# A change to a kernel

A Trainium2 kernel in raw Bass. Each change is traced through the code before it is run; then its result is given, and at the end why.

## The inputs

From the reference program:

~~~python
kernel_name = 'mk_flamingo_gated_d1_seqx_r4_252ca5'
~~~

The reference program's inputs, by name, type and shape:

~~~text
x: float32 [16, 100, 512]
ctx_2048: float32 [16, 361, 512]
g_xattn: float32 [1]
g_ffn: float32 [1]
L0_xattn_Wq: float32 [512, 512]
L0_xattn_Wk: float32 [512, 512]
L0_xattn_Wv: float32 [512, 512]
L0_ffn_router_w: float32 [8, 512]
L0_ffn_w_gate_up: float32 [8, 512, 2048]
L0_ffn_w_down: float32 [8, 1024, 512]
L0_ffn_shared_gate_up: float32 [512, 2048]
L0_ffn_shared_down: float32 [1024, 512]
~~~

## The kernel

This version passes the check below. Parts that the changes do not touch are left out, as marked.

~~~python
from contextlib import ExitStack
from dataclasses import dataclass
import concourse.bass as bass
from concourse import mybir
F32 = mybir.dt.float32
F32R = mybir.dt.float32r
F16 = mybir.dt.float16
U16 = mybir.dt.uint16
I32 = mybir.dt.int32
U32 = mybir.dt.uint32
ALU = mybir.AluOpType
ACT = mybir.ActivationFunctionType
AX = mybir.AxisListType
MULT, ADD, SUB = ALU.mult, ALU.add, ALU.subtract
P = 128
LN_EPS = 1e-5
RMS_EPS = 1e-6
RSQRT_MAGIC = 0x5F3759DF
RSQRT_STEPS = 10
RMS_EVENTS = 1 + RSQRT_STEPS
HD = 16
GH = 4
HW = 2 * HD
UNITS = 5
BLOCKS = 5
LEAD = 15
KEYS, VALUES, QUERIES = "keys", "values", 3
WEIGHT_SLOTS = (-7, -3, -3, -2, -1, 2, 7, 8, 12, 13, 13, 13)
WARM_PRODUCTS = 13
@dataclass(frozen=True)
class Plan:
    tiles: tuple
    projections: tuple
    packs: tuple
    source_slots: tuple
    root_slots: tuple
    root_sums: tuple
    root_last: tuple
    scale_slots: tuple
    high_slots: tuple
    low_slots: tuple
    turn_slots: tuple
FIRST_PLAN = Plan(tiles=(0, 1, 3, 2),
                  projections=((VALUES, 0), (VALUES, 1), (KEYS, 0), (KEYS, 1), (KEYS, 3), (VALUES, 2), (KEYS, 2)),
                  packs=(0, 3, 1, 2), source_slots=(-7, -6, 10, 13), root_slots=(20, 27), root_sums=(slice(0, 3), slice(3, 4)),
                  root_last=(3, 2), scale_slots=(24, 27, 31, 25), high_slots=(24, 28, 32, 25),
                  low_slots=(26, 29, 33, 26), turn_slots=(26, 29, 33, 26))
LATER_PLAN = Plan(tiles=(3, 0, 1, 2),
                  projections=((KEYS, 3), (KEYS, 0), (VALUES, 0), (KEYS, 1), (VALUES, 1), (KEYS, 2), (VALUES, 2)),
                  packs=(3, 0, 1, 2), source_slots=(-4, -1, 6, 12), root_slots=(16, 25),
                  root_sums=(slice(0, 3), slice(3, 4)), root_last=(1, 2),
                  scale_slots=(19, 20, 27, 18), high_slots=(20, 23, 29, 19), low_slots=(22, 25, 31, 21),
                  turn_slots=(22, 25, 31, 21))
PV_SLOT = 2
OUT_TURN_SLOTS = (17, 27)
OUT_JOIN_SLOTS = (25, 33)
RING, MARGIN = 400, 16
BATCHES_SLOT = 4
X_TILE0 = 3
X_PARTS = ((0, 2), (2, 4), (4, 8), (8, 12), (12, 13))
X_SLOTS = (None, -2, 22, 46, 70)
EARLY = 2
ROUTE_START = (120, 240)
ROUTER_SLOT = 112
ROUTE_TURN = (18, 26, 42, 50)
ROUTE_NORMAL = (4, 5, 28, 29)
ROUTE_LOGITS, ROUTE_BACK, ROUTE_RANK = 66, 90, 98
ROUTE_GATED = (94, 95, 100, 101)
ROUTE_RELOAD = 124
FIRST_LOAD_SLOT = 343
FIRST_SLOTS = (347, 348, 353, 354)
FIRST_LOW_SLOTS = (348, 349, 356, 357)
FIRST_PRODUCT_SLOTS = (351, 355, 360)
FIRST_COPY_SLOTS = (361, 362, 364)
SECOND_PRODUCT_SLOTS = (365, 370)
NEXT_PRODUCT_SLOTS = (376, 381, 386)
DOWN_SLOT = 381
# ... lines 78 to 83 stand in the diff
KF = FQ // P
NT = 2
TR = 112
SLOTS = NT * TR
ROUTE_V = 19
ROUTE_STEPS = 15
class Waits:
    def __init__(self, engine):
        self.engine, self.seen = engine, {}
    def wait_ge(self, sem, value):
        if value > self.seen.get(sem.name, 0):
            self.engine.wait_ge(sem, value)
            self.seen[sem.name] = value
class Kernel:
    pass
def carver(arena):
    offset = 0
    def carve(rows, shape, dt):
        nonlocal offset
        count = 1
        for n in shape:
            count *= n
        words = -(-count * mybir.dt.size(dt) // 4)
        view = arena[0:rows, offset:offset + words]
        offset += words
        assert offset <= arena.shape[1]
        if dt != arena.dtype:
            view = view.bitcast(dt)[:, 0:count]
        if len(shape) == 1:
            return view
        names = " ".join("abcd"[:len(shape)])
        return view.rearrange(f"p ({names}) -> p {names}", **dict(zip("abcd", shape)))
    return carve
def lay_out(k, nc, stack):
    def sem(name):
        return stack.enter_context(nc.semaphore(name))
    def sb(name, shape, dt, scope=stack):
        return scope.enter_context(nc.sbuf_tensor(name, shape, dt))
    k.bank = [stack.enter_context(nc.psum_tensor(f"bank{i}", [P, 512], F32)) for i in range(4)]
    k.score_banks = stack.enter_context(nc.psum_tensor("score_banks", [P, 4, 512], F32))
    k.bank += [k.score_banks[:, i, :] for i in range(4)]
    N, B, D, KD, H = k.N, k.B, k.D, k.KD, k.H
    k.ident32 = sb("ident32", [P, P], F32)
    k.gates = sb("gates", [P, 2], F32)
    k.x_all = sb("x_all", [P, B, D], F32)
    k.ln_raw = sb("ln_raw", [N, B, 6], F32)
    k.ln_mv = sb("ln_mv", [N, B, 2], F32)
    k.ln_var = sb("ln_var", [N, B], F32)
    k.ln_rstd = sb("ln_rstd", [N, B], F32)
    k.ln_tmp = sb("ln_tmp", [N, B], F32)
    k.lx_raw = sb("lx_raw", [P, CT, 6], F32)
    k.lx_mv = sb("lx_mv", [P, k.NX, 2], F32)
    k.lx_var, k.lx_rstd, k.lx_tmp = (sb(f"lx_{n}", [P, k.NX], F32) for n in ("var", "rstd", "tmp"))
    k.list_ids = sb("list_ids", [P, k.E, NT], I32)
    xnT1 = sb("xnT1", [P, 2, KD, k.width[1]], F32R)
    k.first_query = [xnT1[:, x, :, 0:P] for x in range(2)]
    k.spill = [sb(f"spill_{p}", [P, KD, k.spilled], F32R) for p in ("hi", "lo")]
    lay_out_routing(k, sb)
    with ExitStack() as staged:
        k.w_stage = [sb(f"w_stage{i}", [P, KD, D], F32, staged) for i in range(2)]
    xnT0 = sb("xnT0", [P, 2, KD, k.width[0]], F32R)
    k.rows = [sb(f"rows{i}", [P, D], F32)[:] for i in range(2)]
    arena_r = sb("arena_f32r", [P, 2 * 3 * KD * D + 2 * 2 * KD * P + 32], F32R)
    arena = sb("arena_f32", [P, 2 * KD * k.M + (1 + k.NMT + 1) * D], F32)
    carve_r, carve = carver(arena_r), carver(arena)
    scope = ExitStack()
    with scope:
# ... lines 151 to 164 left out
        k.kT = [buf(f"kT{i}", [P, H // GH, k.NMT * P], F16) for i in range(2)]
        k.qT = buf("qT", [P, 2, H // GH, MARGIN + RING], F16)
        k.values = [buf(f"values{i}", [P, k.NMT, H, HD + 1], F32) for i in range(2)]
        k.probs = [buf(f"probs{i}", [P, GH, BLOCKS, N], F32) for i in range(2)]
        k.outT = buf("outT", [P, 2, GH, P], U16)
        k.outs = buf("outs", [P, 2, GH, P], U16)
# ... lines 171 to 196 left out
def lay_out_routing(k, sb):
# ... lines 198 to 207 left out
    k.counted = sb("counted", [N, 2, E], F16)
    k.chunk_count = sb("chunk_count", [N, E], F32)
    k.place = sb("place", [N, CT, E], F32)
    k.slot_f = sb("slot_f", [N, CT], F32)
    k.slot = sb("slot", [N, k.B], I32)
    k.token_id = sb("token_id", [N, k.B], I32)
    k.columns = sb("columns", [N, E], F32)
    k.list_base = sb("list_base", [N, E], F32)
    k.before = sb("before", [N, N], F16)
    k.ones16 = sb("ones16", [N, N], F16)
    k.sweep_edges = sb("sweep_edges", [1, k.MAX_SWEEPS], F32)
    k.sweeps_f = sb("sweeps_f", [1, 2], F32)
    k.sweeps = sb("sweeps", [1, 1], I32)
def lay_out_semaphores(k, sem):
    k.x_in = [sem(f"x_in{i}") for i in range(len(X_PARTS))]
    k.batches_in = [sem(f"batches_in{i}") for i in range(2)]
    k.ctx_in = [sem(f"ctx_in{i}") for i in ("_even", "_odd")]
    k.ctx_tile_in = [sem(f"ctx_tile_in{t}") for t in range(k.NMT)]
    k.weights_in = [sem(f"weights_in{i}") for i in range(2 * k.KD)]
    k.gates_in, k.router_in, k.lists_cleared, k.table_out, k.x2_out = (
        sem(n) for n in ("gates_in", "router_in", "lists_cleared", "table_out", "x2_out"))
    k.rows_out = [sem(f"rows_out{i}") for i in range(4)]
    k.x1_out, k.x1_back = ([sem(f"x1_{n}{c}") for c in range(k.NCH)] for n in ("out", "back"))
    k.gates_ready, k.ident32_made, k.constants_made = (
        sem(n) for n in ("gates_ready", "ident32_made", "constants_made"))
    k.w_high, k.w_low, k.rows_cleared = (sem(n) for n in ("w_high", "w_low", "rows_cleared"))
    k.ln_v, k.xn_made = (sem(n) for n in ("ln_v", "xn_made"))
    k.src_turned, k.src_high, k.src_low, k.projected = (
        sem(n) for n in ("src_turned", "src_high", "src_low", "projected"))
    k.v_copied, k.raw_copied, k.squared, k.summed = (
        sem(n) for n in ("v_copied", "raw_copied", "squared", "summed"))
    k.rms_v, k.scaled = (sem(n) for n in ("rms_v", "scaled"))
    k.pack_high, k.pack_low = (sem(n) for n in ("pack_high", "pack_low"))
    k.pack_turned = [sem(f"pack_turned{t}") for t in range(4)]
    k.scored, k.exped, k.weighted, k.outs_cleared, k.outs_taken, k.outs_joined, k.finish_v, k.x1_made = (
        sem(n) for n in ("scored", "exped", "weighted", "outs_cleared", "outs_taken", "outs_joined",
                         "finish_v", "x1_made"))
    k.outs_turned = sem("outs_turned")
    k.last_out_turned, k.inverted, k.outs_divided = (sem(n) for n in ("last_out_turned", "inverted", "outs_divided"))
    k.moe_constants, k.router_high, k.router_low = (
        sem(n) for n in ("moe_constants", "router_high", "router_low"))
    k.rt_normal, k.rt_turned, k.rt_high, k.rt_low, k.rt_small = (
        sem(n) for n in ("rt_normal", "rt_turned", "rt_high", "rt_low", "rt_small"))
    k.logits_made, k.logits_copied, k.logits_turned, k.gate_tanh, k.ranked, k.xs_made = (
        sem(n) for n in ("logits_made", "logits_copied", "logits_turned", "gate_tanh", "ranked", "xs_made"))
    k.counts_made, k.sweeps_v = (sem(n) for n in ("counts_made", "sweeps_v"))
    k.first_high, k.first_low, k.first_copied, k.spill_moved = (
        sem(n) for n in ("first_high", "first_low", "first_copied", "spill_moved"))
    k.shared_down, k.x2_made, k.y_cleared = (sem(n) for n in ("shared_down", "x2_made", "y_cleared"))
    k.first = sweep_semaphores(sem, "first", it0=16, u0=4)
    k.again = sweep_semaphores(sem, "again", it0=0, u0=0)
class Sweep:
    pass
def sweep_semaphores(sem, name, it0, u0):
    r = Sweep()
    r.name, r.it0, r.u0 = name, it0, u0
    r.w_in = [sem(f"{name}_w_in{i}") for i in range(4)]
    r.w_high, r.w_low = sem(f"{name}_w_high"), sem(f"{name}_w_low")
    r.gu, r.silu, r.mult = sem(f"{name}_gu"), sem(f"{name}_silu"), sem(f"{name}_mult")
    r.h_high, r.h_low, r.routed_down = (sem(f"{name}_{n}") for n in ("h_high", "h_low", "routed_down"))
    r.gate_copied, r.gate_summed = sem(f"{name}_gate_copied"), sem(f"{name}_gate_summed")
    r.ids_in = sem(f"{name}_ids_in")
    r.rows_in = [sem(f"{name}_rows_in{i}") for i in range(4)]
    r.xt_turned, r.xt_high, r.xt_low = (sem(f"{name}_{n}") for n in ("xt_turned", "xt_high", "xt_low"))
    r.residual_in = [sem(f"{name}_residual_in{i}") for i in range(NT)]
    r.y_added = sem(f"{name}_y_added")
# ... lines 274 to 280 stand in the diff
    return None if b in (4, 9, 13) else b - sum(b > skipped for skipped in (4, 9, 13))
def plan(b):
    return LATER_PLAN if b else FIRST_PLAN
def tiles_of(b):
    return [t for t in plan(b).tiles if t != QUERIES or query_tile(b) is not None]
def projections_of(b):
    return [(kind, t) for kind, t in plan(b).projections if t in tiles_of(b)]
def without_queries(b):
    return sum(query_tile(i) is None for i in range(b))
def tiles_to(b, t):
    order = plan(b).tiles
    return 4 * b - without_queries(b) + sum(order.index(i) <= order.index(t) for i in tiles_of(b))
def projections_to(b, kind, t):
    order = plan(b).projections
    return 7 * b - without_queries(b) + sum(order.index(i) <= order.index((kind, t)) for i in projections_of(b))
def packs_to(b, t):
    order = plan(b).packs
    return 4 * b - without_queries(b) + sum(order.index(i) <= order.index(t) for i in tiles_of(b))
def roots_to(b, g):
    return 2 * b + g + 1
def root_of(b, t):
    order = plan(b).tiles
    return min(g for g, last in enumerate(plan(b).root_last) if order.index(t) <= order.index(last))
def sums_at(t):
    return (1, 2, 3, 0)[t]
def source_slot(b, t):
    if t == 0 and query_tile(b) is None:
        t = QUERIES
    return plan(b).source_slots[plan(b).tiles.index(t)]
def ring_parts(k, i):
    first, end = P * i, min(P * i + P, k.T)
    edge = first // RING * RING + RING - first
    if first + edge >= end:
        return [(slice(0, end - first), place_of(first, end - first))]
    parts = [(slice(0, edge), place_of(first, edge))]
    for a, c in (((0, P),) if edge < 32 else ((32, 64), (64, P))):
        parts.append((slice(a, c), slice(MARGIN + a - edge, MARGIN + c - edge)))
    return parts
def place_of(token, count):
    return slice(MARGIN + token % RING, MARGIN + token % RING + count)
def queries_turned(k, i):
# ... lines 322 to 329 stand in the diff
    return (3, UNITS)[z]
def last_unit(t):
    return max(u for u in range(UNITS) for _, (_, t_) in blocks_of(u) if t_ == t)
def out_columns(k, g):
    place = g if g < GH else g - GH + 1
    return slice(k.N * place, k.N * place + k.N)
def scoring(k, s):
    return [(b, s - 24 * b) for b in range(k.B) if 0 <= s - 24 * b < 40]
def pv_slot(k, b, u):
    if b == k.B - 1:
        return 5 * u + 5
    return (3, 13, 13, 22, 22)[u]
def route_offsets(s):
    return [(c, s - ROUTE_START[c]) for c in range(EARLY)]
def unit_at(k, s):
    return (s // 24, s % 24 // 5) if 0 <= s < 24 * k.B and s % 24 % 5 == 0 else None
def turn_order(k):
    order = []
    for s in range(k.first_slot, k.last_slot):
        for b, j in preparing(k, s):
            order += [("src", b)] if QUERIES in tiles_of(b) and j == source_slot(b, QUERIES) else []
        for b, i in scoring(k, s):
            order += [("out", b, z) for z in range(2) if b == k.B - 1 and i == LAST_OUT_SLOTS[z]]
        for c, o in route_offsets(s):
            order += [("route", c, i) for i, at in enumerate((*ROUTE_TURN, ROUTE_LOGITS, ROUTE_BACK, ROUTE_RANK))
                      if o == at]
    return order, {name: n for n, name in enumerate(order)}
def product_slot(b, kind, t, m):
    i = plan(b).projections.index((kind, t))
    if b == 0 and i < 4:
        return (24 * (i // 2) + 6 * (m // 3) + 3 * (i % 2) + m % 3) * 24 // 84
    n = 12 * i + m
    return (n - 12) * 10 // 24 if n < 36 and query_tile(b) is None else n * 24 // 84
def taken_slot(b, kind, t):
    return product_slot(b, kind, t, 11) + 1
def pe_warm(k, PE, w):
    w.wait_ge(k.ident32_made, 2)
    for n in range(WARM_PRODUCTS):
        PE.matmul(k.bank[7][:, 0:P], k.ident32[:], k.ident32[:], start=True, stop=True)
def pe_attention(k):
    PE, w = k.PE, Waits(k.PE)
    pe_warm(k, PE, w)
    for s in range(k.first_slot, k.last_slot):
        if unit_at(k, s + 1):
            pe_scores(k, PE, w, s + 1)
        for b, j in preparing(k, s):
            if QUERIES in tiles_of(b) and j == source_slot(b, QUERIES):
                pe_turn_source(k, PE, w, b)
            for kind, t in projections_of(b):
                for m in range(12):
                    if j == product_slot(b, kind, t, m):
                        pe_project(k, PE, w, b, kind, t, m)
        for b, i in scoring(k, s):
            for z in range(2):
                if b == k.B - 1 and i == LAST_OUT_SLOTS[z]:
                    pe_turn_outputs(k, PE, w, b, z)
            for u in range(UNITS):
                if i == pv_slot(k, b, u):
                    pe_weighted_values(k, PE, w, b, u)
        for c, o in route_offsets(s):
            for j in range(CT):
                if o == ROUTE_TURN[j]:
                    pe_route_turn(k, PE, w, c, j)
            if o == ROUTE_LOGITS:
                pe_route_logits(k, PE, w, c)
# ... lines 395 to 407 left out
        if s == NEXT_PRODUCT_SLOTS[2]:
            pe_gate_up(k, k.first, PE, w, 1, 0, 0, 1, k.xnT[1], k.width[1])
    return w
def wait_turn_bank(k, w, name):
    place = k.turn_place[name]
    if place:
        kind, *at = k.turn_names[place - 1]
        if kind == "src":
            w.wait_ge(k.src_low, tiles_to(at[0], QUERIES))
        elif kind == "out":
            w.wait_ge(k.finish_v, 2 * at[1] + 2)
        else:
            wait_route_taken(k, w, *at)
def pe_turn_source(k, PE, w, b):
    w.wait_ge(k.ident32_made, 2)
    w.wait_ge(k.xn_made, query_tile(b) + 1)
    wait_turn_bank(k, w, ("src", b))
    bank, rows, xn = k.bank[0], k.rows_of(k.NMT, b), x_tile(k, b)
    for j in range(k.KD):
        turned = PE.transpose(bank[:, P * j:P * j + rows], xn[:, P * j:P * j + P], k.ident32[0:rows, 0:rows])
    turned.then_inc(k.src_turned, 1)
def pe_project(k, PE, w, b, kind, t, m):
    rows, j, (a, c) = k.rows_of(t, b), m // 3, PAIR[m % 3]
    place = projections_to(b, kind, t) - 1
    bank = projection_bank(k, b, kind, t)
    which = 2 if t == QUERIES else 0 if kind == VALUES else 1
    weight = k.wqT[c][:, j] if t == QUERIES else k.wkvT[c][:, j, 1 - which, :]
    w.wait_ge(k.w_low, k.KD * which + j + 1)
    if m == 0:
        w.wait_ge(k.src_low, tiles_to(b, t))
        if place >= 5:
            b_, kind_, t_ = k.projections[place - 2]
            if kind_ == VALUES:
                w.wait_ge(k.v_copied, 3 * b_ + t_ + 1)
            else:
                w.wait_ge(k.squared, tiles_to(b_, t_))
    src = source_buffer(k, b, t)[a]
    product = PE.matmul(bank[0:rows, :], src[:, j, 0:rows], weight, start=(m == 0), stop=(m == 11))
    if m == 11:
        product.then_inc(k.projected, 1)
def pe_scores(k, PE, w, s):
    b, u = unit_at(k, s)
    n = UNITS * b + u
    w.wait_ge(k.pack_turned[k.NMT], queries_turned(k, (k.N * b + k.N - 1) // P + 1))
    for t in sorted({t for _, (_, t) in blocks_of(u)}):
        w.wait_ge(k.pack_turned[t], 16 * (b + 1))
    w.wait_ge(k.exped, n)
    w.wait_ge(k.squared, 3)
    queries = place_of(k.N * b, k.N)
    for r, (_, (block, t)) in enumerate(blocks_of(u)):
        for part in range(2):
            for j in range(GH):
                rows = slice(HW * j, HW * j + HW)
                product = PE.matmul(k.score_banks[:, j, k.N * r:k.N * r + k.N],
                                    k.kT[b % 2][rows, block, P * t:P * t + P], k.qT[rows, part, block, queries],
                                    start=(part == 0), stop=(part == 1))
    product.then_inc(k.scored, 1)
def pe_weighted_values(k, PE, w, b, u):
    n = UNITS * b + u
    w.wait_ge(k.outs_cleared, 1)
    w.wait_ge(k.v_copied, 3 * b + max(t for _, (_, t) in blocks_of(u)) + 1)
    w.wait_ge(k.exped, n + 1)
    for r, (place, (block, t)) in enumerate(blocks_of(u)):
        w.wait_ge(k.outs_taken, 2 * b + (GH <= block < 2 * GH - 1))
        m = k.rows_of(t, b)
# ... lines 473 to 479 stand in the diff
    wait_turn_bank(k, w, ("out", b, z))
    w.wait_ge(k.first_copied, 3)
    bank = k.bank[0]
    for j in range(4):
        turned = PE.transpose(bank[0:k.N, P * j:P * j + P], last_outs(k)[:, j, :], k.ident32[:])
    turned.then_inc(k.last_out_turned, 1)
def act_attention(k):
    A, w = k.A, Waits(k.A)
    for t in range(2):
        load_context_tile(k, A, t)
    for i, g in enumerate((k.g_xattn, k.g_ffn)):
        A.dma_start(k.gates[:, i:i + 1], g.rearrange("(a n) -> a n", a=1).to_broadcast([P, 1])).then_inc(k.gates_in, 16)
    for s in range(k.first_slot, k.last_slot):
        for n in (n for n, at in enumerate(WEIGHT_SLOTS) if prep_start(0) + at == s):
            act_weight_high(k, A, w, n)
        if s == prep_start(0) + 16:
            w.wait_ge(k.constants_made, k.n_constants)
        if unit_at(k, s):
            act_exp(k, A, w, s)
        for b, j in preparing(k, s):
            for t in tiles_of(b):
                if j == source_slot(b, t) + 1:
                    act_source_high(k, A, w, b, t)
        if s == prep_start(0) + 16:
            w.wait_ge(k.gates_in, 32)
            A.activation(k.gates[:], k.gates[:], ACT.Tanh).then_inc(k.gates_ready, 1)
        for b, j in preparing(k, s):
            for kind, t in projections_of(b):
                if j == taken_slot(b, kind, t):
                    (act_copy_values if kind == VALUES else act_take_heads)(k, A, w, b, t)
            for t in tiles_of(b):
                if j == plan(b).high_slots[t]:
                    act_pack_high(k, A, w, b, t)
        for b, i in scoring(k, s):
            for z in range(2):
                if i == pv_slot(k, b, half_units(z) - 1) + 1:
                    act_take_outputs(k, A, w, b, z)
        if s == ROUTER_SLOT:
            w.wait_ge(k.router_in, 16)
            A.activation(k.wrT[:, :, 0, :], k.w_router_raw[:], ACT.Copy).then_inc(k.router_high, 1)
        for c, o in route_offsets(s):
            for j in range(CT):
                if o == ROUTE_TURN[j] + 1:
                    act_route_high(k, A, w, c, j)
            if o == ROUTE_LOGITS + 1:
                act_route_logits(k, A, w, c)
            if o == ROUTE_BACK + 2:
                act_route_gate(k, A, w, c)
        for n in range(4):
            if s == FIRST_SLOTS[n]:
                act_first_high(k, A, w, n)
        if s == DOWN_SLOT:
            act_part_high(k, k.first, A, w, 2)
    return w
def weight_views(k, n):
    kind, j = divmod(n, k.KD)
    split = [t[:, j, :] for t in k.wqT] if kind == 2 else [t[:, j, 1 - kind, :] for t in k.wkvT]
    return k.w_stage[kind % 2][:, j, :], *split
def act_weight_high(k, A, w, n):
    src, high, _ = weight_views(k, n)
    w.wait_ge(k.weights_in[n % (2 * k.KD)], 16 * (n // (2 * k.KD) + 1))
    A.activation(high, src, ACT.Copy).then_inc(k.w_high, 1)
def source_views(k, b, t):
    rows = k.rows_of(t, b)
    if t < k.NMT:
# ... lines 545 to 548 left out
def source_buffer(k, b, t):
    return k.first_query if (b, t) == (0, QUERIES) else k.srcT[(tiles_to(b, t) - 1) % 2]
# ... lines 551 to 564 left out
def projection_bank(k, b, kind, t):
    place = projections_to(b, kind, t) - 1
    return k.bank[place + 2 if place < 5 else 2 + place % 2]
# ... lines 568 to 587 left out
    rows = k.rows_of(t, b)
    pack = k.q_pack[0:rows, 0].rearrange("p h (s d) -> p h s d", s=2)
    return rows, k.q_raw, pack, k.q_pack[0:rows, 1, :, 0:HD]
def normed_view(k, b, t):
    rows = k.rows_of(t, b)
    return (k.k_raw[0:rows, t, :] if t < k.NMT else k.q_raw[0:rows]).rearrange("p (h d) -> p h d", d=HD)
def act_pack_high(k, A, w, b, t):
    rows, _, high, _ = pack_views(k, b, t)
    w.wait_ge(k.scaled, packs_to(b, t))
    if t == k.NMT:
        w.wait_ge(k.pack_turned[t], queries_turned(k, query_tile(b)))
    else:
        w.wait_ge(k.pack_turned[(2, 1, 0)[t]], 16 * (b + (t == 2)))
    src = normed_view(k, b, t).unsqueeze(2)
    A.activation(high[0:rows], src if t < k.NMT else src.to_broadcast([rows, k.H, 2, HD]), ACT.Copy).then_inc(k.pack_high, 1)
def act_exp(k, A, w, s):
    b, u = unit_at(k, s)
    n, blocks = UNITS * b + u, len(blocks_of(u))
    w.wait_ge(k.scored, n + 1)
    w.wait_ge(k.weighted, n - 1)
    A.activation(k.probs[n % 2][:, :, 0:blocks, :],
                 k.score_banks[:, :, 0:blocks * k.N].rearrange("p j (r n) -> p j r n", r=blocks),
                 ACT.Exp, scale=float(HD) ** -0.5).then_inc(k.exped, 1)
def last_outs(k):
    whole = k.outT[:].rearrange("p h r n -> p (h r n)").bitcast(F32)
    return whole[:, 0:GH * k.N].rearrange("p (r n) -> p r n", r=GH)
def act_take_outputs(k, A, w, b, z):
    w.wait_ge(k.weighted, UNITS * b + half_units(z))
    if (b, z) == (k.B - 1, 1):
        w.wait_ge(k.last_out_turned, 1)
    else:
        w.wait_ge(k.outs_turned, 16 * (2 * b + z))
    src = k.bank[1][:, k.N * z:k.N * z + GH * k.N]
    if b + 1 < k.B:
        halves = src.bitcast(U16).rearrange("p (r n h) -> p h r n", r=GH, h=2)
        A.activation(k.outT[:, :, :, 0:k.N], halves, ACT.Copy).then_inc(k.outs_taken, 1)
    else:
        A.activation(last_outs(k), src.rearrange("p (r n) -> p r n", r=GH), ACT.Copy).then_inc(k.outs_taken, 1)
def dve_attention(k):
    V, w = k.V, Waits(k.V)
    V.memset(k.bank[1][:, 0:(GH + 1) * k.N], 0.0).then_inc(k.outs_cleared, 1)
    for s in range(k.first_slot, k.last_slot):
        for n in (n for n, at in enumerate(WEIGHT_SLOTS) if prep_start(0) + at == s):
            dve_weight_low(k, V, w, n)
        if s == prep_start(0) + 2:
            w.wait_ge(k.constants_made, 2)
            w.wait_ge(k.ident32_made, 2)
        if s == prep_start(0) + 16:
            w.wait_ge(k.constants_made, k.n_constants)
        for b, j in preparing(k, s):
            for t in tiles_of(b):
                if j == source_slot(b, t) + 2:
                    dve_source_low(k, V, w, b, t)
        for c in range(len(X_PARTS)):
            if c:
                dve_layer_norm(k, V, w, 0, c, s - X_SLOTS[c])
            elif s == prep_start(0) - 2:
                for step in range(CT):
                    dve_layer_norm(k, V, w, 0, c, step)
            elif s == prep_start(0):
                for step in range(CT, CT + 2):
                    dve_layer_norm(k, V, w, 0, c, step)
        for b, i in scoring(k, s):
            for z in range(2):
                if b == k.B - 1 and i == LAST_OUT_SLOTS[z] + 1:
                    dve_finish_last(k, V, w, b, z)
# ... lines 654 to 660 stand in the diff
                    dve_sum_squares(k, V, w, b, t)
            for t in tiles_of(b):
                if j == plan(b).scale_slots[t]:
                    dve_scale(k, V, w, b, t)
                if j == plan(b).low_slots[t]:
                    dve_pack_low(k, V, w, b, t)
            for g in range(len(plan(b).root_slots)):
                if j == plan(b).root_slots[g]:
                    dve_rms(k, V, w, b, g)
        for c in range(k.NCH - 1):
            dve_layer_norm(k, V, w, 1, c, s - 96 * (c + 1) - 22)
        if s == ROUTER_SLOT + 1:
            w.wait_ge(k.router_high, 1)
            V.tensor_tensor(k.wrT[:, :, 1, :], k.w_router_raw[:], k.wrT[:, :, 0, :].bitcast(F32),
                            SUB).then_inc(k.router_low, 1)
        for c, o in route_offsets(s):
            for j in range(CT):
                if o == ROUTE_NORMAL[j]:
                    dve_route_normal(k, V, w, c, j)
                if o == ROUTE_TURN[j] + 2:
                    dve_route_low(k, V, w, c, j)
                if o == ROUTE_GATED[j]:
                    dve_route_gated(k, V, w, c, j)
            if o == ROUTE_BACK + 1:
                dve_route_top(k, V, w, c)
            if o == ROUTE_BACK + 3:
                dve_route_gate(k, V, w, c)
            if o == ROUTE_RANK + 1:
                dve_route_place(k, V, w, c)
            if o == ROUTE_RANK + 2:
                dve_route_slot(k, V, w, c)
        for n in range(4):
            if s == FIRST_LOW_SLOTS[n]:
                dve_first_low(k, V, w, n)
        for n in range(3):
            if s == FIRST_COPY_SLOTS[n]:
                dve_first_copy(k, V, w, n)
        for j in range(CT):
            if s == LATE_NORMAL_SLOTS[j]:
                dve_route_normal(k, V, w, EARLY, j)
        for step in range(CT - 1):
            if s == LATE_STATS_SLOTS[step]:
                dve_layer_norm(k, V, w, 1, k.NCH - 1, step)
        if s == DOWN_SLOT:
            dve_part_low(k, k.first, V, w, 2)
    return w
def rsqrt_step(engine, y, t, x, i):
    if i == 0:
        return engine.tensor_scalar(y.bitcast(I32), x.bitcast(I32), -0.5, float(RSQRT_MAGIC), MULT, ADD)
    if i % 3 == 1:
        return engine.scalar_tensor_tensor(out=t, in0=y, scalar=-0.5, in1=y, op0=MULT, op1=MULT)
    if i % 3 == 2:
        return engine.tensor_tensor(t, t, x, MULT)
    return engine.scalar_tensor_tensor(out=y, in0=t, scalar=1.5, in1=y, op0=ADD, op1=MULT)
def dve_weight_low(k, V, w, n):
    src, high, low = weight_views(k, n)
    w.wait_ge(k.w_high, n + 1)
    V.tensor_tensor(low, src, high.bitcast(F32), SUB).then_inc(k.w_low, 1)
def ln_part(x1, c):
    return (CT * c, CT * c + CT) if x1 else X_PARTS[c]
def ln_done(x1, c):
    done = 0
    for at in [(0, i) for i in range(len(X_PARTS))] + [(1, i) for i in range(4)]:
        first, end = ln_part(*at)
        done += 2 * (end - first) + 1 + RSQRT_STEPS
        if at == (x1, c):
            return done
def dve_layer_norm(k, V, w, x1, c, step):
    raw, mv, var, rstd, tmp = ((k.lx_raw, k.lx_mv, k.lx_var, k.lx_rstd, k.lx_tmp),
                               (k.ln_raw, k.ln_mv, k.ln_var, k.ln_rstd, k.ln_tmp))[x1]
    first, end = ln_part(x1, c)
    before = ln_done(x1, c) - 1 - RSQRT_STEPS
    if 0 <= step < end - first:
# ... lines 734 to 737 left out
        rows, place = (k.N, first + step) if x1 else (min(P, k.T - P * (first + step)), X_TILE0 + first + step)
        if not x1 and c:
            w.wait_ge(k.ln_v, ln_done(0, c - 1))
        V.bn_stats(raw[0:rows, first + step if x1 else step, :], k.x_all[0:rows, place, :]).then_inc(k.ln_v, 1)
# ... lines 742 to 758 left out
def dve_normalise_x(k, V, w, b):
    i, rows, x = query_tile(b), k.rows_of(k.NMT, b), x_tile(k, b)
    w.wait_ge(k.ln_v, ln_done(0, [c for c, (first, end) in enumerate(X_PARTS) if first <= i < end][0]))
# ... lines 762 to 769 left out
def dve_rms(k, V, w, b, g):
    tiles = plan(b).root_sums[g]
    if query_tile(b) is None and tiles.start == sums_at(QUERIES):
        tiles = slice(1, tiles.stop)
    s, root, tmp = (t[:, tiles, :] for t in (k.sumsq[b % 2], k.rms[b % 2], k.rms_tmp))
    before = RMS_EVENTS * (roots_to(b, g) - 1)
# ... lines 776 to 866 left out
def route_bank(k, c, i):
    return k.bank[0] if c < EARLY else k.bank[2 + route_place(c, i) % 2]
def route_place(c, i):
    return 2 + 7 * (c - EARLY) + i
def wait_route_bank(k, w, c, i):
    place = route_place(c, i)
    if c < EARLY:
        wait_turn_bank(k, w, ("route", c, i))
    elif place < 4:
        w.wait_ge((k.first.mult, k.first.silu)[place % 2], place)
    else:
        c_, i_ = divmod(place - 4, 7)
        wait_route_taken(k, w, c_ + EARLY, i_)
# ... lines 880 to 886 left out
def row_buffer(k, c, j):
    return j % 2 if c < EARLY else j
def rows_stored(c, j):
    return 2 * c if c < EARLY else c - EARLY + (2 * EARLY if j < 2 else 0)
def turned_part(k, c, chunk, x):
    return k.spill[x] if chunk >= EARLY > c else k.xnT[chunk][x]
# ... lines 893 to 895 left out
        first, end = max(t0, P * k.tile0[c]), min(t1, P * k.tile0[c] + k.width[c])
# ... lines 897 to 908 left out
def pe_route_logits(k, PE, w, c):
# ... lines 910 to 913 left out
    for chunk, columns, place in token_parts(k, k.CW * c, k.CW * c + k.CW):
        for i in range(k.KD):
            both = k.wrT[:, i].rearrange("p s e -> p (s e)")
            for x in range(2):
                made = PE.matmul(bank[0:2 * k.E, place], both, turned_part(k, c, chunk, x)[:, i, columns],
# ... lines 919 to 949 left out
def act_route_high(k, A, w, c, j):
    w.wait_ge(k.rt_turned, CT * c + j + 1)
    if c < EARLY:
# ... lines 953 to 971 left out
def dve_route_normal(k, V, w, c, j):
# ... lines 973 to 975 left out
    w.wait_ge(k.rows_cleared, 2 if c < EARLY else 4)
    w.wait_ge(k.rows_out[i], 16 * rows_stored(c, j))
    if c < EARLY:
# ... lines 979 to 989 left out
    before = ROUTE_V * c
# ... lines 991 to 997 left out
    b0, before = CT * c, ROUTE_V * c
# ... lines 999 to 1011 left out
def dve_route_gated(k, V, w, c, j):
# ... lines 1013 to 1015 left out
    if c < EARLY:
# ... lines 1017 to 1019 left out
def dve_route_place(k, V, w, c):
    before = ROUTE_V * c
# ... lines 1022 to 1024 left out
    V.tensor_tensor(k.place[:], route_bank(k, c, CT + 2)[0:k.N, 0:CT * k.E].rearrange("n (j e) -> n j e", j=CT),
# ... lines 1026 to 1030 left out
    V.tensor_tensor(k.place[:], k.place[:], k.onehot[:], MULT).then_inc(k.rt_small, 1)
def dve_route_slot(k, V, w, c):
    b0, before = CT * c, ROUTE_V * c
    w.wait_ge(k.rt_small, before + 17)
    V.tensor_reduce(k.slot_f[:], k.place[:], AX.X, ADD).then_inc(k.rt_small, 1)
    w.wait_ge(k.rt_small, before + 18)
    V.tensor_copy(k.slot[:, b0:b0 + CT], k.slot_f[:]).then_inc(k.rt_small, 1)
def dve_route(k, V, w, c, step):
    if step < CT and c > EARLY:
# ... lines 1040 to 1072 left out
    first, end = k.tile0[c], k.tile0[c + 1]
# ... lines 1074 to 1118 left out
    first, end = X_PARTS[c]
# ... lines 1120 to 1132 left out
def sp_turn_pack(k, SP, w, b, t):
# ... lines 1134 to 1141 left out
    for rows, place in ring_parts(k, i):
        SP.dma_start(k.qT[:].rearrange("p s a n -> p (s a) n")[:, :, place],
# ... lines 1144 to 1149 left out
def sp_attention(k):
# ... lines 1151 to 1163 left out
    for s in range(k.first_slot, k.last_slot):
        for b, j in preparing(k, s):
            for t in tiles_of(b):
                if j == plan(b).turn_slots[t]:
                    sp_turn_pack(k, SP, w, b, t)
            if j == source_slot(b, 2) + 2 and b + 2 < k.B:
# ... lines 1170 to 1215 left out
def act_first_high(k, A, w, n):
    src, high, _ = first_views(k, n)
    w.wait_ge(k.first.w_in[n % 2], 16)
    w.wait_ge(k.projected, projections_to(k.B - 1, KEYS, QUERIES))
# ... lines 1220 to 1246 left out
def pe_gate_up(k, r, PE, w, it, u, j, which, xs, width, share=0, shares=1):
# ... lines 1248 to 1254 left out
    if r.it0 and it == 0:
# ... lines 1256 to 1259 left out
        else:
            wait_route_taken(k, w, EARLY - 1, CT + 2)
# ... lines 1262 to 1272 left out
    for i in range(k.KD * share // shares, k.KD * (share + 1) // shares):
        for n, (a, x) in enumerate(PAIR):
            made = PE.matmul(bank[:, 0:width], weight[a][:, i, :], xs[x][:, i, 0:width],
                             start=(i == 0 and n == 0), stop=(i == k.KD - 1 and n == 2))
    if share == shares - 1:
        made.then_inc(r.gu, 1)
def pe_expert_gate(k, r, PE, w, n, j):
    it, u, xs = r.it0 + n, r.u0 + n, k.xn_both[n // k.NQ % 2]
    bank = k.bank[product_bank(r, it, j, 0)]
    high, low = (t[:].rearrange("p (k f) -> p k f", k=k.KD)[:, :, P * j:P * j + P] for t in k.w_split[u % 3][0])
    w.wait_ge(r.w_low, 3 * u + 1)
    if n:
        w.wait_ge(r.gate_summed, 2 * n + j - 1)
    else:
        w.wait_ge(r.silu, 2 * it)
    for i in range(k.KD):
        PE.matmul(bank[:, 0:2 * SLOTS].rearrange("p (x n) -> p x n", x=2), high[:, i, :], xs[:, :, i, 0:SLOTS],
                  start=(i == 0), stop=False)
        made = PE.matmul(bank[:, 0:SLOTS], low[:, i, :], xs[:, 0, i, 0:SLOTS], start=False, stop=(i == k.KD - 1))
    made.then_inc(r.gu, 1)
def act_copy_gate(k, r, A, w, n, j):
    it = r.it0 + n
    w.wait_ge(r.gu, 4 * it + 2 * j + 1)
    w.wait_ge(r.h_low, 2 * it + j - 1)
    A.activation(k.hidden[j][:, 0:SLOTS], k.bank[product_bank(r, it, j, 0)][:, SLOTS:2 * SLOTS],
                 ACT.Copy).then_inc(r.gate_copied, 1)
def dve_sum_gate(k, r, V, w, n, j):
    gate = k.hidden[j][:, 0:SLOTS]
    w.wait_ge(r.gate_copied, 2 * n + j + 1)
    V.tensor_tensor(gate, k.bank[product_bank(r, r.it0 + n, j, 0)][:, 0:SLOTS], gate, ADD).then_inc(r.gate_summed, 1)
def act_silu_expert(k, r, A, w, n, j):
    gate = k.hidden[j][:, 0:SLOTS]
    w.wait_ge(r.gate_summed, 2 * n + j + 1)
    A.activation(gate, gate, ACT.Silu).then_inc(r.silu, 1)
def act_silu(k, r, A, w, it, j, width):
    w.wait_ge(r.gu, 4 * it + 2 * j + 1)
    w.wait_ge(r.h_low, 2 * it + j - 1)
    gate = k.bank[product_bank(r, it, j, 0)]
    if r.it0 and it == 0:
        w.wait_ge(k.first_copied, 2 * j + 1)
        gate = k.hidden[j]
    A.activation(k.hidden[j][:, 0:width], gate[:, 0:width], ACT.Silu).then_inc(r.silu, 1)
def act_h_high(k, r, A, w, it, j, width):
    w.wait_ge(r.mult, 2 * it + j + 1)
    if 2 <= it < r.it0 + 2:
        w.wait_ge(k.shared_down, shared_downs(k, it - 1))
    elif it >= r.it0 + 2:
        w.wait_ge(r.routed_down, NT * (it - r.it0 - 1))
    A.activation(k.hT[it % 2][0][:, j, 0:width], k.hidden[j][:, 0:width], ACT.Copy).then_inc(r.h_high, 1)
def dve_mult(k, r, V, w, it, j, width):
    h = k.hidden[j][:, 0:width]
    w.wait_ge(r.silu, 2 * it + j + 1)
    w.wait_ge(r.gu, 4 * it + 2 * j + 2)
    up = k.bank[product_bank(r, it, j, 1)]
    if r.it0 and (it, j) == (0, 0):
        w.wait_ge(k.first_copied, 2)
        up = k.up_first
    V.tensor_tensor(h, up[:, 0:width], h, MULT).then_inc(r.mult, 1)
def dve_h_low(k, r, V, w, it, j, width):
    w.wait_ge(r.h_high, 2 * it + j + 1)
    V.tensor_tensor(k.hT[it % 2][1][:, j, 0:width], k.hidden[j][:, 0:width],
                    k.hT[it % 2][0][:, j, 0:width].bitcast(F32), SUB).then_inc(r.h_low, 1)
def pe_down(k, r, PE, w, it, u, r0, rows, bank, first, last):
    weight = [t[:].rearrange("p (k n) -> p k n", k=KF) for t in k.w_split[u % 3][2]]
    w.wait_ge(r.w_low, 3 * u + 3)
    w.wait_ge(r.h_low, 2 * it + 2)
    for j in range(KF):
        for n, (h, a) in enumerate(((0, 0), (0, 1), (1, 0))):
            made = PE.matmul(bank[0:rows, :], k.hT[it % 2][h][:, j, r0:r0 + rows], weight[a][:, j, :],
# ... lines 1342 to 1351 stand in the diff
    q, c = divmod(it, 4)
    if not c:
        return []
    return [2 + it - max(0, q)]
def pe_shared(k, PE, w):
    r = k.first
    for it in range(16):
        q, c = divmod(it, 4)
        point = shared_points(it)
        w.wait_ge(k.rt_low, k.parts_before[CT * c + CT])
        if c == EARLY:
            w.wait_ge(k.spill_moved, 2)
        for j in range(KF):
            for which in range(2):
                if it > 1 or it == 1 and j:
                    pe_gate_up(k, r, PE, w, it, q, j, which, k.xnT[c], k.width[c])
                for chunk, step in route_at(point):
                    pe_route(k, PE, w, chunk, step)
                point += 1
        if it:
            pe_shared_down(k, r, PE, w, it - 1, point)
        if it == 14:
            for i in range(NT):
                pe_turn_rows(k, r, PE, w, 0, i)
        if it == 7:
            w.wait_ge(k.rt_small, ROUTE_V * 3 + 16)
            wait_route_bank(k, w, k.NCH, 0)
            PE.matmul(route_bank(k, k.NCH, 0)[0:k.N, 0:k.E], k.ones16[:], k.counted[:, k.NCH % 2, :], start=True,
                      stop=True).then_inc(k.counts_made, 1)
def pe_shared_down(k, r, PE, w, it, point):
    c = it % 4
    for j in range(4):
        t = k.tile0[c] + j
        if t < k.tile0[c + 1]:
            user = it - 1 if k.tile0[(it - 1) % 4] + j < k.tile0[(it - 1) % 4 + 1] else it - c - 1
            w.wait_ge(k.x2_made, shared_downs(k, user) + j + 1 if user >= 0 else 0)
            if it == 0:
                w.wait_ge(r.silu, 3 + j // 2)
                w.wait_ge(r.mult, 3 + j // 2)
            made = pe_down(k, r, PE, w, it, it // 4, P * j, min(P, k.T - P * t), k.bank[4 + j], True, True)
            made.then_inc(k.shared_down, 1)
        for chunk, step in route_at(point + j):
            pe_route(k, PE, w, chunk, step)
def act_shared(k, A, w):
    r = k.first
    w.wait_ge(k.pack_low, k.all_tiles)
    for it in range(16):
        point = shared_points(it)
        for j in range(KF):
            for chunk, step in route_at(point):
                act_route(k, A, w, chunk, step)
            if it or j == 0:
                act_silu(k, r, A, w, it, j, k.width[it % 4])
            for chunk, step in route_at(point + 1):
                act_route(k, A, w, chunk, step)
            if (it, j) == (0, 0):
                act_silu(k, r, A, w, 0, 1, k.width[0])
                w.wait_ge(k.x1_made, 2 * k.B)
            act_h_high(k, r, A, w, it, j, k.width[it % 4])
            point += 2
        if it:
            act_shared_out(k, A, w, it - 1, point)
        for part in shared_splits(it):
            act_part_high(k, r, A, w, part)
        if it == 13:
            act_load_ids(k, r, A, w, 0)
# ... lines 1418 to 1420 left out
def act_shared_out(k, A, w, it, point):
    q, c = divmod(it, 4)
    for j in range(CT):
        for chunk, step in route_at(point + j):
# ... lines 1425 to 1430 left out
def dve_shared(k, V, w):
    r = k.first
    w.wait_ge(k.x1_made, 2 * k.B)
    for it in range(16):
        point = shared_points(it)
        for j in range(KF):
            for p in (point, point + 1):
                for step, at in enumerate(LAST_NORM_POINTS):
                    if p == at:
# ... lines 1440 to 1447 left out
            point += 2
        if it:
            dve_shared_add(k, V, w, it - 1, point)
# ... lines 1451 to 1457 left out
def dve_shared_add(k, V, w, it, point):
    q, c = divmod(it, 4)
    for j in range(4):
        t = k.tile0[c] + j
        for chunk, step in route_at(point + j):
# ... lines 1463 to 1482 left out
def pool_shared(k, G, w):
    r = k.first
    w.wait_ge(k.projected, k.all_projections)
    for x in range(2):
        G.tensor_copy(k.xnT[EARLY][x][:, :, 0:k.spilled], k.spill[x][:]).then_inc(k.spill_moved, 1)
    w.wait_ge(k.x1_made, 2 * k.B)
    for c in range(EARLY):
        pool_list(k, G, w, c)
    for point in range(shared_points(16)):
        for chunk, step in route_at(point):
# ... lines 1493 to 1564 left out
    first = 3 * (r.u0 + 1 + n)
# ... lines 1566 to 1651 left out
def build_program(nc, x, ctxT, g_xattn, g_ffn, w_q, w_k, w_v, w_router, w_gate_up, w_down,
# ... lines 1653 to 1658 left out
    k.B, k.N, k.D = x.shape
# ... lines 1660 to 1664 left out
    k.sources = [(b, t) for b in range(k.B) for t in tiles_of(b)]
    k.projections = [(b, kind, t) for b in range(k.B) for kind, t in projections_of(b)]
    k.all_tiles, k.all_projections = len(k.sources), len(k.projections)
    k.first_slot, k.last_slot = prep_start(0) - 8, 24 * k.B + 6
# ... lines 1669 to 1675 left out
    k.EARLY_T = EARLY * k.CW
    k.parts_before = [sum(len(token_parts(k, k.N * i, k.N * i + k.N)) for i in range(b)) for b in range(k.B + 1)]
    k.spilled = k.EARLY_T - P * k.tile0[EARLY]
# ... lines 1679 to 1775 left out
~~~

## The check

Each version is built for the chip and then run in the instruction-level simulator with its race detector on. The run must end, and the outputs must be finite and agree with the reference within bounds. A version can fail by a data race, a semaphore race, a deadlock, NaN or inf, wrong values, a read of memory that it has not written, or a refusal by the build. The simulator fills memory that was never written with NaN and refuses most reads of bytes that still belong to an earlier tile.

## Change 1, to the kernel above

~~~diff
--- before.py
+++ after.py
@@ -78,6 +78,8 @@
 LATE_NORMAL_SLOTS = (363, 364, 367, 368)
 LATE_STATS_SLOTS = (371, 372, 376)
 LAST_NORM_POINTS = (7, 12, 13)
+LATE_ROUTE_POINTS = (5, 6, 7, 8, 9, 9, 10, 11, 12, 12, 13, 14, 14, 15, 15,
+                     16, 16, 17, 17, 18, 18, 19, 20, 21, 21, 22, 23, 23, 24, 24)
 PAIR = ((0, 0), (0, 1), (1, 0))
 CT = 4
 FQ = 256
@@ -274,7 +276,7 @@
     r.y_out = [sem(f"{name}_y_out{i}") for i in range(NT)]
     return r
 def preparing(k, s):
-    return [(b, s - prep_start(b)) for b in range(k.B) if -8 <= s - prep_start(b) < 40]
+    return [(b, s - prep_start(b)) for b in range(k.B) if -9 <= s - prep_start(b) < 40]
 def prep_start(b):
     return 24 * (b - 2) + LEAD
 def query_tile(b):
@@ -322,8 +324,8 @@
     return 16 * sum(len(ring_parts(k, n)) for n in range(i))
 LAST_OUT_SLOTS = (18, 27)
 def block_order():
-    half = [(r, t) for t in range(3) for r in range(GH)]
-    return half + [(2 * GH - 1, t) for t in range(3)] + [(r, t) for t in range(3) for r in range(GH, 2 * GH - 1)]
+    first, rest = (0, 1, 2, 3, 2 * GH - 1), (4, 5, 6)
+    return [(r, t) for half in (first, rest) for t in range(3) for r in half]
 def blocks_of(u):
     return list(enumerate(block_order()))[BLOCKS * u:BLOCKS * u + BLOCKS]
 def half_units(z):
@@ -473,7 +475,7 @@
         for j in range(GH):
             product = PE.matmul(k.bank[1][HW * j:HW * j + HD + 1, out_columns(k, block)],
                                 k.values[b % 2][0:m, t, GH * block + j, :], k.probs[n % 2][0:m, j, r, :],
-                                start=(place in (0, 12)), stop=(place in (11, 23)), skip_group_check=True)
+                                start=(place in (0, 15)), stop=(place in (14, 23)), skip_group_check=True)
     product.then_inc(k.weighted, 1)
 def pe_turn_outputs(k, PE, w, b, z):
     w.wait_ge(k.outs_taken, 2 * b + z + 1)
@@ -654,7 +656,7 @@
                 if b + 1 < k.B and i == OUT_JOIN_SLOTS[z] + 2:
                     dve_invert(k, V, w, b, z)
         for b, j in preparing(k, s):
-            if QUERIES in tiles_of(b) and j == source_slot(b, QUERIES) - 4:
+            if QUERIES in tiles_of(b) and j == source_slot(b, QUERIES) - 5:
                 dve_normalise_x(k, V, w, b)
             for t in tiles_of(b):
                 if j == taken_slot(b, KEYS, t) + 1:
@@ -1342,10 +1344,7 @@
                              start=(first and j == 0 and n == 0), stop=(last and j == KF - 1 and n == 2))
     return made
 def route_at(point):
-    def ahead(p):
-        return max(0, p - 5) + max(0, min(p, 10) - 5) + max(0, min(p, 18) - 14)
-    return [(EARLY + n // ROUTE_STEPS, n % ROUTE_STEPS) for n in range(ahead(point), ahead(point + 1))
-            if n < 2 * ROUTE_STEPS]
+    return [(EARLY + n // ROUTE_STEPS, n % ROUTE_STEPS) for n, at in enumerate(LATE_ROUTE_POINTS) if at == point]
 def shared_points(it):
     return 8 * it - 4 if it else 0
 def shared_splits(it):
~~~

### Trace

1. Hunks in order.
 - Adds `LATE_ROUTE_POINTS`, 30 points.
 - Widens `preparing` from j ≥ -8 to j ≥ -9.
 - `block_order` puts block 7 beside blocks 0-3 for each key tile. This touches `score_banks`, `probs`, the `kT` and `values` reads, and bank 1.
 - The bank 1 flags become start at places 0 and 15, stop at 14 and 23.
 - `dve_normalise_x` moves from source slot - 4 to - 5.
 - `route_at` reads the table instead of computing `ahead`.

2. Block order by hand. The first part has 3×5 = 15 places and the rest has 3×3 = 9, so 24 in all. Unit 0 is (0,1,2,3,7) at t=0, unit 1 the same at t=1, unit 2 the same at t=2. Unit 3 is (4,0),(5,0),(6,0),(4,1),(5,1) and unit 4 is (6,1),(4,2),(5,2),(6,2). Before, places 15 to 23 were the same list, so units 3 and 4 are unchanged. Every (block, t) occurs once, and the shapes stay at 5,5,5,5,4 blocks.

3. Does bank 1 still accumulate correctly? `out_columns` puts blocks 0-3 at columns 0-3, block 7 at 4, and blocks 4-6 at 1-3. Row slice `HW * j` gives one quadrant per j. At place 0 each j starts, and by the Trainium skill's PSUM page that clears the bits of the whole bank in the quadrant. The t=0 products of blocks 1, 2, 3 and 7 then find clear bits and overwrite; t=1 and t=2 add. Place 15 (block 4, t=0, unit 3, r=0) clears again, when the five sums are already complete. Only bits are cleared, so block 7's data in column 4 stays. Blocks 5 and 6 overwrite their old columns. A start left at 12 would have cleared bits between t=2's block 2 (place 12) and its neighbours, but the flag moved with the order.

4. Can a take collide with a write? Half 0 is taken after `w.wait_ge(k.weighted, UNITS * b + half_units(z))`, 5b+3, which is after place 14. The next PE write is block 4, which waits `outs_taken` ≥ 2b+1. Block 7 of batch b+1 now lands in unit 0 instead of unit 2. Its wait is `outs_taken` ≥ 2(b+1), and the second take of batch b, which reads columns 1-4, supplies that count. The bank is free before place 0 of every batch.

5. Are score inputs waited for? `pe_scores` builds its `pack_turned` waits from `blocks_of(u)`: t=0 for u0, t=1 for u1, t=2 for u2. Old u0 needed t=0 and 1, and u1 needed 1 and 2, so needs only move later. For b=0 the last key turn is at j=33, s=0, and u2 is scored at s=9. In PV, `v_copied` ≥ 3b+max t+1 is 3b+1 for unit 0. Both plans list VALUES in order 0,1,2, so that count means tile 0. `k.squared` ≥ 3 still guards the aliased score banks.

6. Does reuse of `kT` or `values` lose a guard? `last_unit` gave 3, 4, 4 for t=0,1,2 before, and (4,0),(4,1),(6,2) in units 3 and 4 give 3, 4, 4 now. Any wait formed from it is unchanged.

7. The normalise. For b=0 the slot is 10-5 = 5, s=-28. For b ≥ 1 it is -4-5 = -9, which the widened window reaches; with the old window it would never have run. Does DVE wait on its own later work? Part 0 statistics run at s=-35 and -33, and b=1 normalises at -18. Part 1 begins at -2 with six steps, ending at 3; b=2 (prep_start 15) normalises at 6. Part 2 ends at 27 and b=5 (tile 4) asks at 78. Part 3 ends at 51 and b=10 (tile 8) asks at 198. Part 4 ends at 75 and b=15 (tile 12) asks at 318. The six-step length is inferred from part 0's `range(CT, CT + 2)`. PE still waits `xn_made` ≥ query_tile+1. The body's writes are left out.

8. Do other users of `preparing` react to j=-9? Source slots are ≥ -7, product slots for b ≥ 1 are ≥ 0, and the pack and root slots are positive. `turn_order` tests equality with the source slot. The printed users gain nothing else.

9. The route table. The old `ahead` gave chunk 2 points 5,5,6,6,7,7,8,8,9,9,10,11,12,13,14 and chunk 3 points 14,15,15,16,16,17,17,18,19,20,...,25. The new one gives chunk 2 5,6,7,8,9,9,10,11,12,12,13,14,14,15,15 and chunk 3 16,16,17,17,18,18,19,20,21,21,22,23,23,24,24. Fifteen plus fifteen entries, nondecreasing, so each engine still issues steps 0 to 29 in one order. Only chunk 3's step 14 is earlier.

10. Earliest side: chunk 3 needs its layer norm, which `LAST_NORM_POINTS` ends at point 13; its step 0 is at 16. Chunk 2's turn 1 is place 3 and waits `silu` ≥ 3, given by it=1, j=0, whose first product precedes PE's point 4. The steps start at 5. No inversion.

11. Latest side, the deadlock question. At it=2 PE waits `rt_low` ≥ `parts_before[12]` before points 12 and up, so the transposes for chunk 2's lows must sit in points ≤ 11: steps 0 to 7 (formerly 0 to 11). At it=3, before point 20, the transposes for chunk 3's lows must sit in points ≤ 19: steps 0 to 6 (formerly 0 to 8). If the fourth low were step 7 or later, PE would wait on a transpose behind it in its own queue. The bodies that number the lows are left out. `if step < CT and c > EARLY` puts normals at steps 0-3; a turn, high and low each one step further would end the fourth low at step 6. That fits the limit, though it is not shown.

12. Later consumers: it=7 waits `rt_small` ≥ 3·19+16, at point 52, after the last route step at 24. Chunk 2's shared add comes at points 24-27, when its steps ended at 15; chunk 3's is at 32 and up, against 24. A pair within one point only runs consecutive steps back to back.

13. Weighing: no fault follows from the printed lines. The riskiest new access is block 7's accumulation in bank 1 from unit 0 on, closed by the moved start and stop flags and the `outs_taken` ≥ 2b wait. The remaining doubt is a deadlock at it=3 if chunk 3's lows end past step 6. The forecast is that the version passes.

Verdict before the run: it passes the check (chance of passing: 85 in 100).

### Result

The version passed the check. It also gave the right result on a Trainium2 chip.

## Why change 1 passed

A near version deadlocked:

~~~text
DeadlockException: Deadlock detected!
simulate(): machine quiescent with 38 timeline(s) still parked — deadlock:
  core 0 I-1167: parked on SemWait { wait: SyncWait { sync_type: semaphore, id: 145, ant_name: Some("src_turned"), wait_mode: sem_ge_imm, wait_value: Some(2), wait_reg: None }, receive_overhead_ns: 8 }
  core 0 I-3149: parked on SemWait { wait: SyncWait { sync_type: semaphore, id: 146, ant_name: Some("src_high"), wait_mode: sem_ge_imm, wait_value: Some(5), wait_reg: None }, receive_overhead_ns: 7 }
[cut]
~~~

From that version to this one:

~~~diff
--- before.py
+++ after.py
@@ -277,5 +277,5 @@
     return r
 def preparing(k, s):
-    return [(b, s - prep_start(b)) for b in range(k.B) if -8 <= s - prep_start(b) < 40]
+    return [(b, s - prep_start(b)) for b in range(k.B) if -9 <= s - prep_start(b) < 40]
 def prep_start(b):
     return 24 * (b - 2) + LEAD
~~~

The easiest place to break is the normalise for later batches. For every b ≥ 1 with queries, `LATER_PLAN` puts QUERIES first, so its source slot is -4, and `j == source_slot(b, QUERIES) - 5` asks for j = -9. `dve_normalise_x` is called only from the loop over `preparing(k, s)`, so the widened `-9 <= s - prep_start(b) < 40` is what makes that call exist. Batch 0 needs j = 10 - 5 = 5 and is safe either way.

The near version keeps `-8`, the only line that differs. Its j starts at -8, so the call is never issued for b ≥ 1. `pe_turn_source` for b = 1 then waits `w.wait_ge(k.xn_made, query_tile(b) + 1)`, which is 2, and likely parks there; that entry is not among the two printed. The printed waits follow from it: `src_turned` 2 is the second query tile's transpose, and `src_high` 5 is `tiles_to(1, QUERIES)` = 4 + 1. The engines behind I-1167 and I-3149 are likely ScalarE and VectorE.

The rule comes from the code: an instruction whose slot lies outside the loop window is never issued. The Trainium skill's hang guidance names the same class, unsatisfiable semaphore waits. The chip result of the near version is not run.

The trace in hindsight. Step 7 decided it: it found j = -9 for b ≥ 1 and said "with the old window it would never have run", which the near version's deadlock bears out.

Step 6 is false in "(4,0),(4,1),(6,2) in units 3 and 4 give 3, 4, 4": (4,1) is place 18, unit 3; the 4 for t=1 comes from (6,1), place 20. The totals 3, 4, 4 stand.

Step 12 is false in "at point 52": that wait follows the loop and `pe_shared_down`, after points 52 to 59; still later than 24.

Step 11's fourth low at step 6 was a guess over left-out bodies; the run settles that no deadlock came of it. Its "If the fourth low were step 7 or later, PE would wait on a transpose behind it in its own queue" does not follow: by the step's own spacing a low at step 7 has its transpose at step 5, point 18, which PE issues before the wait at it=3. Step 7's six-step length was inferred too.

To carry over. When a slot-scheduled instruction is moved earlier, compute its new offset for each plan and check that the loop window still reaches it; outside the window it is silently never issued and its waiters hang.
